# A change to a kernel

A Trainium2 kernel in raw Bass. Each change is traced through the code before it is run; then its result is given, and at the end why.

## The inputs

From the reference program:

~~~python
kernel_name = 'mk_flamingo_gated_d2_seqx_r8_0d108c'
~~~

The reference program's inputs, by name, type and shape:

~~~text
x: float32 [8, 128, 128]
ctx_512: float32 [8, 77, 64]
g_xattn: float32 [2]
g_ffn: float32 [2]
L0_xattn_Wq: float32 [128, 1024]
L0_xattn_Wk: float32 [64, 1024]
L0_xattn_Wv: float32 [64, 1024]
L0_xattn_Wo: float32 [1024, 128]
L0_xattn_bo: float32 [128]
L0_ffn_Wqkv: float32 [6, 128, 3072]
L0_ffn_q_scale: float32 [6, 64]
L0_ffn_k_scale: float32 [6, 64]
L0_ffn_Wo: float32 [6, 1024, 128]
L0_ffn_ln_g: float32 [6, 128]
L0_ffn_ln_b: float32 [6, 128]
L0_ffn_W1: float32 [6, 128, 682]
L0_ffn_b1: float32 [6, 682]
L0_ffn_W2: float32 [6, 341, 128]
L0_ffn_b2: float32 [6, 128]
L1_xattn_Wq: float32 [128, 128]
L1_xattn_bq: float32 [128]
L1_xattn_Wk: float32 [64, 128]
L1_xattn_bk: float32 [128]
L1_xattn_Wv: float32 [64, 128]
L1_xattn_bv: float32 [128]
L1_xattn_Wo: float32 [128, 128]
L1_xattn_bo: float32 [128]
L1_ffn_gate: float32 [128, 8]
L1_ffn_experts_w1: float32 [8, 128, 512]
L1_ffn_experts_w2: float32 [8, 512, 128]
L1_ffn_experts_w3: float32 [8, 128, 512]
~~~

## The kernel

This version passes the check below. Parts that the changes do not touch are left out, as marked.

~~~python
from contextlib import ExitStack
import numpy as np
import concourse.bass as bass
from concourse import mybir
F32 = mybir.dt.float32
F32R = mybir.dt.float32r
BF16 = mybir.dt.bfloat16
U32 = mybir.dt.uint32
ALU = mybir.AluOpType
ACT = mybir.ActivationFunctionType
AX = mybir.AxisListType
P = 128
B = 8
CTX = 77
CD = 64
H = 16
GH = 8
HD = 64
HC = 8
DEPTH = 6
F = 341
FC = (F + P - 1) // P
FR = F - (FC - 1) * P
E = 8
EH = 512
EC = EH // P
UNITS = 2 * B
# ... lines 28 to 30 left out
EPS = 1e-5
QKV = 3 * H * HD
CYCLES = UNITS * DEPTH // 4
A0 = 0
B0 = UNITS
C0 = UNITS * (1 + DEPTH)
def rotary_tables():
    half = np.arange(0, HD, 2, dtype=np.float32)
# ... lines 39 to 64 left out
def build(nc, t, out):
    ctx = ExitStack()
    with ctx:
        def sb(name, shape, dt=F32):
            return ctx.enter_context(nc.sbuf_tensor(name, shape, dt))
        def sem(name):
            return ctx.enter_context(nc.semaphore(name))
        ident = sb("ident", [P, P])
# ... lines 73 to 81 left out
        tgate = sb("tgate", [P, 4])
        bias_row = sb("bias_row", [P, 2, P])
        resid = sb("resid", [P, B, P])
        local = sb("local", [P, B, P])
        normed = sb("normed", [P, B, P])
        stats = sb("stats", [P, B, 6])
        moments = sb("moments", [P, B, 2])
        rstd = sb("rstd", [P, B])
# ... lines 90 to 101 left out
        xn_high, xn_low = (w[:, 4 * EH:6 * EH].rearrange("p (f n) -> p f n", f=2) for w in (w_high, w_low))
# ... lines 103 to 116 left out
        gate_w = sb("gate_w", [P, E])
# ... lines 118 to 120 left out
        x_parts = sb("x_parts", [P, 2, P], F32R)
# ... lines 122 to 124 left out
        safe_var = sb("safe_var", [P, B])
        minus_half = sb("minus_half", [P, 2 * GH])
# ... lines 127 to 133 left out
        ctx_stage = sb("ctx_stage", [P, 2, CTX])
        kc_t = sb("kc_t", [CD, 2, B * CTX])
        kc_heads = sb("kc_heads", [CD, 2, GH, CTX])
# ... lines 137 to 142 stand in the diff
        heads_out = sb("heads_out", [P, GH * HD])
        heads_t = sb("heads_t", [P, 4, P])
        pair_n = sb("pair_n", [P, 2, P])
# ... lines 146 to 153 left out
        silu = sb("silu", [P, 2, 4 * P])
# ... lines 155 to 162 left out
        ps = ctx.enter_context(nc.psum_tensor("ps", [P, 8, 512], F32))
        QK_BANK, S_BANK, T_BANK, V_BANK, O_BANK = 0, 2, 4, 6, 7
        LOADS = {"ident": 1, "const": 5, "x": 1, "ctx": 3, "wa": 4, "small": 4, "tab": 6, "wc": 8, "wqkv": 1, "wo_b": 1,
                 "ffn_in": 7, "ffn_out": 3, "up0": 2, "up1": 2, "down0": 1, "down1": 1}
        loaded = {n: sem("loaded_" + n) for n in LOADS}
        def landed(eng, name, times=1):
            eng.wait_ge(loaded[name], 16 * LOADS[name] * times)
        let_pass = sem("let_pass")
        def wait_alone(eng, semaphore, value):
            eng.wait_ge(semaphore, value)
            eng.sem_inc(let_pass, 1)
        const_ready = sem("const_ready")
        ones_ready = sem("ones_ready")
        tg_ready = sem("tg_ready")
        ln_var, sg_sb = sem("ln_var"), sem("sg_sb")
        prep_ps, prep_act, prep_dve = sem("prep_ps"), sem("prep_act"), sem("prep_dve")
        ln_stats, ln_mom, ln_rstd, ln_out = sem("ln_stats"), sem("ln_mom"), sem("ln_rstd"), sem("ln_out")
        resid_done = sem("resid_done")
        stage_ready = sem("stage_ready")
        stage_high = sem("stage_high")
        high_sb, low_sb, e_split = sem("high_sb"), sem("low_sb"), sem("e_split")
        xt_ps, xt_sb = sem("xt_ps"), sem("xt_sb")
        k_stage = sem("k_stage")
        qk_ps, v_ps, v_sb = sem("qk_ps"), sem("v_ps"), sem("v_sb")
        raw_sb, sq_sb, ss_sb, rn_sb, un_sb, rot_sb, ra_sb = (
            sem(n) for n in ("raw_sb", "sq_sb", "ss_sb", "rn_sb", "un_sb", "rot_sb", "ra_sb"))
        t_ps, t_sb = sem("t_ps"), sem("t_sb")
        s_ps, max_sb, sub_sb, p_sb = (sem(n) for n in ("s_ps", "max_sb", "sub_sb", "p_sb"))
        pt_ps, pt_sb, pv_ps, rs_sb, o_sb = (sem(n) for n in ("pt_ps", "pt_sb", "pv_ps", "rs_sb", "o_sb"))
        ot_ps, ot_sb, y_ps, y_sb = (sem(n) for n in ("ot_ps", "ot_sb", "y_ps", "y_sb"))
        sh_ps, sh_sb, fs_sb, fm_sb, fv_sb, fr_sb, fn_sb, fx_ps, fx_sb, fg_ps, fc_sb, fa_ps, fg_sb, fh_sb, fy_ps, fy_sb = (
# ... lines 194 to 199 stand in the diff
        table_back = sem("table_back")
        stored = sem("stored")
        def slots(eng, slot):
            def pair(b, lo, hi, nxt):
                for g in range(2):
                    slot(b, g, lambda d, g=g: lo <= g + d <= hi, nxt)
            pair(0, 0, 9, True)
            pair(1, -2, 9, True)
            with eng.Fori(2, B - 1) as b:
# ... lines 209 to 228 left out
        LN_C, LN_D = 2, 3
        block = ctx.enter_context(nc.Block())
        @block.sync
        def _(sp):
# ... lines 233 to 252 left out
            for k, name in enumerate(("L0_ffn_q_scale", "L0_ffn_k_scale")):
                rows = t[name].rearrange("l d -> (l d)").partition_broadcast(P).rearrange("p (l d) -> p l d", l=DEPTH)
                load(rot_tab[:, :, k, 0, :], rows, "tab")
                for a in range(2):
                    half = HD // 2
# ... lines 258 to 330 left out
            sp.wait_ge(ey_sb, 2 * E)
            sp.dma_start(out.rearrange("b s d -> s b d"), resid[:]).then_inc(stored, 16)
            sp.wait_ge(stored, 16)
        @block.tensor
        def _(pe):
            def prepare():
# ... lines 337 to 345 left out
                for b in range(B):
                    tr = pe.transpose(ps[:, 4 + b // 4, (b % 4) * CTX:(b % 4) * CTX + CTX],
                                      ctx_twice[:, b, :, :], ident[0:CTX, 0:CTX])
                tr.then_inc(prep_ps, 1)
                pe.wait_ge(prep_act, 2)
                for h in range(H):
                    r = slice(HD * (h % 2), HD * (h % 2) + HD)
                    pe.matmul(ps[:, 6 + h % 2, (h // 2) * CD:(h // 2) * CD + CD], wq_t[r, h // 2, :],
                              wkv_t[r, 0, h // 2, :], start=True, stop=True)
                for h in range(H):
                    r = slice(HD * (h % 2), HD * (h % 2) + HD)
# ... lines 357 to 369 stand in the diff
                mm.then_inc(prep_ps, 1)
            def transpose_x(count, parts):
                pe.wait_ge(stage_ready, count)
                for k in range(parts):
                    src = x_stage[:] if parts == 1 else x_stages[:, k, :].bitcast(F32)
                    tr = pe.transpose(ps[:, T_BANK, k * P:k * P + P], src, ident[:])
# ... lines 376 to 393 left out
            def weigh_values(keys, width, value):
                for at in range(GH):
                    mm = pe.matmul(ps[:, V_BANK + at // 4, (at % 4) * width:(at % 4) * width + width],
                                   probs_t[0:keys, at, :], value(at), start=True, stop=True)
                mm.then_inc(pv_ps, 1)
            def cross_attention(kind, n0, b0):
                hd = HC if kind == "C" else HD
                def slot(b, g, has, nxt):
                    n = n0 + 2 * b + g
                    if has(0):
                        if g == 0:
                            pe.wait_ge(xt_sb, 2 * (b0 + b + 1))
                        if has(-2):
                            pe.wait_ge(t_sb, n - 1)
                        if has(-4):
                            pe.wait_ge(y_sb, n - 3)
                        if kind == "A":
                            for j in range(4):
                                h = g * GH + 2 * j
                                mm = pe.matmul(ps[:, QK_BANK + g, j * P:j * P + P], w_qk[:, h:h + 2, :], x_t[:],
                                               start=True, stop=True)
                        else:
                            mm = pe.matmul(ps[0:CD, QK_BANK + g, 0:P], wq_c[:, g * CD:g * CD + CD], x_t[:],
                                           start=True, stop=True)
                        mm.then_inc(t_ps, 1)
                    if has(-2):
                        pe.wait_ge(p_sb, n - 1)
# ... lines 421 to 426 stand in the diff
                        pe.wait_ge(t_sb, n)
                        pe.wait_ge(k_stage, n if kind == "A" else n - C0 + UNITS)
# ... lines 429 to 431 left out
                        for j in range(4):
                            for k in range(2):
                                r = slice(HD * k, HD * k + HD)
                                if kind == "A":
                                    mm = pe.matmul(ps[:, S_BANK + k, j * CTX:(j + 1) * CTX], qk_t[r, j, :],
                                                   ctx_stage[r, gs, :], start=True, stop=True)
                        if kind == "C":
                            for k in range(2):
                                mm = pe.matmul(ps[:, S_BANK + k, 0:4 * CTX], qk_t[0:CD, 0, :],
                                               kc_heads[:, gs, 4 * k:4 * k + 4, :], start=True, stop=True)
                        mm.then_inc(s_ps, 1)
                    if has(-3):
# ... lines 444 to 446 left out
                        if kind == "C":
                            mm = pe.matmul(o, heads_t[0:CD, 0, :], wo_c[:, gy, :], start=True, stop=True)
                        else:
                            for j in range(4):
                                mm = pe.matmul(o, heads_t[:, j, :], w_vo[:, 4 * gy + j, :], start=(j == 0), stop=(j == 3))
                        mm.then_inc(y_ps, 1)
# ... lines 453 to 468 left out
            def local_layers():
                def slot(c, s, has, ff, nxt, more):
# ... lines 471 to 530 left out
                    if has(-1):
# ... lines 532 to 539 left out
                        elif ff(-2):
                            done, each = ((fx_sb, 1), (fc_sb, 2), (fh_sb, FC))[s - 1]
# ... lines 542 to 544 left out
                        for j in range(4):
                            for k in range(2):
                                r = slice(HD * k, HD * k + HD)
                                mm = pe.matmul(ps[:, S_BANK + k, j * P:(j + 1) * P], qk_t[r, j, :], qk_t[r, 4 + j, :],
# ... lines 549 to 564 left out
                def feed_forward(c, s, ff):
                    if s == 0 and ff(-3):
# ... lines 567 to 569 left out
                        for b in range(2):
                            o = ps[:, S_BANK + 1, b * P:b * P + P]
                            for k in range(FC):
                                w = P if k < FC - 1 else FR + 1
                                mm = pe.matmul(o, pair_hid[0:w, k, b * P:b * P + P], w2_b[0:w, k, :],
                                               start=(k == 0), stop=(k == FC - 1))
                        mm.then_inc(fy_ps, 1)
# ... lines 577 to 579 left out
                    if s == 0:
                        pe.wait_ge(y_sb, B0 + 4 * (c - 1))
                        for b in range(2):
                            mm = pe.matmul(ps[:, S_BANK, b * CD:b * CD + CD], down[:],
                                           local[:, bass.ds(b_in + b, 1), CD:P], start=True, stop=True)
                        mm.then_inc(sh_ps, 1)
# ... lines 586 to 590 left out
                    if s >= 2:
                        off, ready = ((F, fg_ps), (0, fa_ps))[s - 2]
# ... lines 593 to 596 left out
                        for k in range(FC):
                            w = P if k < FC - 1 else FR
                            mm = pe.matmul(ps[0:w, S_BANK + k // 2, (k % 2) * 2 * P:(k % 2 + 1) * 2 * P],
                                           w1_b[:, off + k * P:off + k * P + w], pair_t[:], start=True, stop=True)
                        mm.then_inc(ready, 1)
# ... lines 602 to 622 stand in the diff
                            pe.wait_ge(eg_sb, q - 1)
                            pe.wait_ge(eh_sb, q - 1)
                        for j, done in enumerate((eg_ps, eu_ps)):
                            product(ps[:, 2 * j + c % 2, :], up_high[:, k, j, c * P:c * P + P],
                                    up_low[:, k, j, c * P:c * P + P], xn_high[:, hf, :], xn_low[:, hf, :])\
                                .then_inc(done, 1)
                def down_proj(e, k, hf, first):
                    s = 2 * e + hf
                    if hf == 0:
                        pe.wait_ge(loaded[f"down{k}"], (e - k) * 8 + 16)
                    pe.wait_ge(eh_sb, (s + 1) * EC)
                    if not first:
                        pe.wait_ge(ey_sb, s - 1)
                    for b in range(4):
                        for c in range(EC):
                            mm = pe.matmul(ps[:, 4 + hf, b * P:b * P + P], hidden[:, hf, c, b * P:b * P + P],
                                           w_down[:, k, c, :], start=(c == 0), stop=(c == EC - 1))
                    mm.then_inc(ey_ps, 1)
                def expert_pair(e, first, last):
                    for k in range(2):
                        for hf in range(2):
                            s = 2 * k + hf
                            if not (last and s == 3):
# ... lines 646 to 652 stand in the diff
                expert_pair(E - 2, False, True)
            prepare()
# ... lines 655 to 661 stand in the diff
            local_layers()
            cross_attention("C", C0, B + B * DEPTH)
            experts()
        @block.scalar
        def _(act):
            def prepare():
                landed(act, "small")
                act.activation(tgate[:], gates[:], ACT.Tanh).then_inc(tg_ready, 1)
# ... lines 670 to 680 left out
            def prepare_second():
                act.wait_ge(prep_ps, 3)
                landed(act, "wc")
                for g in range(2):
                    act.activation(kc_t[:, g, :].rearrange("p (a c) -> p a c", a=2),
                                   ps[0:CD, 2 + 2 * g:4 + 2 * g, 0:4 * CTX], ACT.Identity,
                                   bias=bqk_c[:, 1, g:g + 1]).then_inc(prep_act, 1)
            def upper_weights(l, g):
                act.wait_ge(loaded["wqkv"], 16 * l + 16)
                act.activation(weight_groups(w_high)[:, g], weight_groups(raw)[:, g], ACT.Copy).then_inc(high_sb, 1)
            def copy_x(count, shift):
# ... lines 692 to 694 left out
                dst = x_parts[:] if shift else x_t[:].unsqueeze(1)
# ... lines 696 to 717 left out
            def cross_attention(kind, n0, b0):
                def slot(b, g, has, nxt):
                    n = n0 + 2 * b + g
                    if has(-1):
                        act.wait_ge(t_ps, n)
                        if has(-2):
                            act.wait_ge(s_ps, n - 1)
                        gq = (g - 1) % 2
                        if kind == "A":
                            act.activation(qk_t[:, 0:4, :].rearrange("p c n -> p (c n)"), ps[:, QK_BANK + gq, :],
                                           ACT.Copy).then_inc(t_sb, 1)
                        else:
                            act.activation(qk_t[0:CD, 0, :], ps[0:CD, QK_BANK + gq, 0:P], ACT.Identity,
                                           bias=bq_scaled[:, gq:gq + 1], scale=HC ** -0.5).then_inc(t_sb, 1)
                    if has(-2):
                        exponent(n - 2, has, CTX)
                    if has(-3):
                        copy_heads(n - 3, has, kind == "A")
                    if has(-2):
                        copy_probs(n - 2, has, CTX)
                    if g == 1 and nxt:
                        copy_x(b0 + b + 2, 0)
                    if kind == "A" and isinstance(b, int) and b == B - 1:
                        upper_weights(0, g)
                copy_x(b0 + 1, 0)
                slots(act, slot)
            def local_layers():
                def slot(c, s, has, ff, nxt, more):
# ... lines 746 to 769 left out
                    if has(-1):
# ... lines 771 to 773 left out
                        act.activation(qk_t[:].rearrange("p (a c) n -> p a (c n)", a=2),
                                       ps[:, QK_BANK:QK_BANK + 2, :], ACT.Copy).then_inc(t_sb, 1)
# ... lines 776 to 782 left out
                    if s == 2 and ff(-2):
# ... lines 784 to 788 left out
                        if ff(-3):
                            act.wait_ge(table_back, c - 2)
                        act.activation(table_call[:], tgate[:, 0:1], ACT.Exp).then_inc(table_back, 1)
# ... lines 792 to 810 stand in the diff
            local_layers()
            cross_attention("C", C0, B + B * DEPTH)
# ... lines 813 to 826 stand in the diff
                    if kind == "A":
                        pool.tensor_copy(ctx_stage[:, g, :], ctx_t[:, bass.ds(b, 1), :].rearrange("p a c -> p (a c)"))\
                            .then_inc(k_stage, 1)
                    else:
                        src = kc_t[:, g, bass.ds(b * CTX, CTX)].unsqueeze(1).to_broadcast([CD, GH, CTX])
                        pool.tensor_tensor(kc_heads[:, g, :, :], src,
                                           head_of[:].unsqueeze(2).to_broadcast([CD, GH, CTX]), ALU.mult)\
                            .then_inc(k_stage, 1)
                slots(pool, slot)
            def local_units():
                def slot(c, s, has, ff, nxt, more):
                    m = 4 * c + s
                    half = HD // 2
# ... lines 840 to 843 left out
                    if has(0):
# ... lines 845 to 847 left out
                        pool.tensor_tensor(rot_cos[:], raw_qk[:], table(0, 0, HD), ALU.mult).then_inc(rot_sb, 1)
                        for a in range(2):
                            other = half * (1 - a)
                            pool.tensor_tensor(rot_sin[:, :, :, half * a:half * a + half],
                                               raw_qk[:, :, :, other:other + half], table(1, half * a, half),
                                               ALU.mult).then_inc(rot_sb, 1)
                    if s == 0 and ff(-2):
                        wait_alone(pool, fm_sb, 2 * (c - 1))
                        pool.tensor_scalar(pair_var[:], pair_mom[:, :, 1], EPS, None, ALU.add).then_inc(fv_sb, 1)
                        wait_alone(pool, fv_sb, c - 1)
                        pool.tensor_tensor(pair_rstd[:], pair_var[:], minus_half[:, 0:2], ALU.pow).then_inc(fr_sb, 1)
                    if has(0):
                        wait_alone(pool, ss_sb, m + 1)
                        if has(-1):
                            wait_alone(pool, un_sb, m)
# ... lines 863 to 868 stand in the diff
            pool.memset(vc_ones[:, :, :, HC:HC + 1], 1.0).then_inc(ones_ready, 1)
# ... lines 870 to 896 stand in the diff
                dve.tensor_copy(high, whole).then_inc(done, 1)
                dve.wait_ge(done, before + 1)
                dve.tensor_tensor(low, whole, high.bitcast(F32), ALU.subtract).then_inc(done, 1)
            def lower_weights(l, g):
                high, low, whole = (weight_groups(w)[:, g] for w in (w_high, w_low, raw))
                dve.wait_ge(high_sb, 2 * l + g + 1)
                dve.tensor_tensor(low, whole, high.bitcast(F32), ALU.subtract).then_inc(low_sb, 1)
# ... lines 904 to 918 left out
            def divide_heads(n, has, hd):
                if hd == HD:
                    heads = [ps[:, V_BANK:V_BANK + 2, 0:4 * (hd + 1)].rearrange("p a (h d) -> p a h d", h=4)]
                else:
                    row = GH * (hd + 1)
                    heads = []
                    for a in range(2):
                        first = 4 * a * (hd + 1)
# ... lines 927 to 945 left out
            def subtract_max(n, has, keys):
# ... lines 947 to 951 left out
                if has(-3):
                    dve.wait_ge(p_sb, n)
# ... lines 954 to 960 stand in the diff
                    if has(-3):
                        divide_heads(n - 3, has, hd)
                    if g == 1 and nxt:
                        stage(src, b + 1, b0 + b + 1)
                    if has(-1):
                        subtract_max(n - 1, lambda d: has(d + 1), CTX)
                    if has(-3):
                        dve.wait_ge(y_ps, n - 2)
                        if has(-4):
                            dve.wait_ge(y_sb, n - 3)
                        k = 0 if kind == "A" else 1
# ... lines 972 to 984 stand in the diff
                    b_now, _ = in_layer(c)
                    b_last, _ = in_layer(c - 1) if has(-4) else (0, 0)
                    if has(-3):
                        divide_heads(n - 3, has, HD)
                    if has(-1):
                        dve.wait_ge(rn_sb, m)
                        dve.wait_ge(ra_sb, m)
                        dve.tensor_tensor(turned[:], turned[:], rnorm[:].rearrange("p (a h) -> p a h", a=2)
                                          .unsqueeze(3).to_broadcast([P, 2, GH, HD]), ALU.mult).then_inc(un_sb, 1)
# ... lines 994 to 998 left out
                    if has(0):
# ... lines 1000 to 1002 left out
                        dve.tensor_reduce(sumsq[:], squares[:], AX.X, ALU.add).then_inc(ss_sb, 1)
                    if has(-3):
                        dve.wait_ge(y_ps, n - 2)
                        if has(-4):
                            dve.wait_ge(y_sb, n - 3)
                        x = local[:, bass.ds(b_now if s == 3 else b_last + (s + 1) // 2, 1), :]
                        dve.tensor_tensor(x, ps[:, V_BANK, 0:P].rearrange("p (a d) -> p a d", a=1), x, ALU.add)\
                           .then_inc(y_sb, 1)
                    if s == 1 and nxt:
                        stage_parts(b_now + 1, B + 2 * c + 1)
                    if s == 3 and nxt:
                        if ff(-3):
                            dve.wait_ge(fy_sb, c - 2)
                        stage_parts(in_layer(c + 1)[0], B + 2 * c + 2)
                    if has(0):
# ... lines 1018 to 1020 left out
                        dve.tensor_tensor(turned[:], rot_cos[:], rot_sin[:], ALU.add).then_inc(ra_sb, 1)
                    if has(-1):
                        subtract_max(n - 1, lambda d: has(d + 1), P)
                    if s == 0 and ff(-2):
                        dve.wait_ge(fr_sb, c - 1)
# ... lines 1026 to 1031 stand in the diff
                        x = local[:, bass.ds(in_layer(c - 3)[0], 2), :]
                        dve.tensor_tensor(x, ps[:, S_BANK + 1, 0:2 * P].rearrange("p (b d) -> p b d", b=2), x, ALU.add)\
                           .then_inc(fy_sb, 1)
# ... lines 1035 to 1037 left out
                    if s == 0:
                        x = local[:, bass.ds(b_in, 2), 0:CD]
                        dve.wait_ge(y_sb, B0 + 4 * (c - 1))
# ... lines 1041 to 1050 left out
                    if s == 1:
                        dve.wait_ge(loaded["ffn_in"], (l_in + 1) * (16 * LOADS["ffn_in"]))
                        dve.wait_ge(fx_ps, c - 1)
                        dve.tensor_scalar(pair_t[:], ps[:, S_BANK, 0:2 * P], ln_b[:, 0:1], ln_b[:, 1:2],
                                          ALU.mult, ALU.add).then_inc(fx_sb, 1)
# ... lines 1056 to 1062 left out
                    if s == 3:
                        dve.wait_ge(fa_ps, c - 1)
                        dve.wait_ge(fg_sb, FC * (c - 1))
                        for k in range(FC):
                            w = P if k < FC - 1 else FR
                            dve.scalar_tensor_tensor(pair_hid[0:w, k, :],
                                                     ps[0:w, S_BANK + k // 2, (k % 2) * 2 * P:(k % 2 + 1) * 2 * P],
# ... lines 1070 to 1080 stand in the diff
                    done[0] += 1
                    ins.then_inc(rt_own, 1)
                    return done[0]
                dve.wait_ge(lg_ps, 1)
                n = own(dve.tensor_copy(logits[:].rearrange("p b e -> p (b e)"), ps[:, 7, 0:B * E]))
                dve.wait_ge(rt_own, n)
                for b in range(B):
                    ins = dve.max(top[:, b, :], logits[:, b, :])
                n = own(ins)
                dve.wait_ge(rt_own, n)
                for b in range(B):
                    ins = dve.max_index(top_at[:, b, :], top[:, b, :], logits[:, b, :])
                n = own(ins)
                dve.wait_ge(rt_own, n)
                n = own(dve.tensor_tensor(pair_w[:, 0, :], top[:, :, 1], top[:, :, 0], ALU.subtract))
                n = own(dve.tensor_copy(top_atf[:], top_at[:]))
                dve.wait_ge(rt_act, 1)
                n = own(dve.tensor_scalar(pair_w[:, 2, :], pair_w[:, 1, :], 1.0, None, ALU.add))
                dve.wait_ge(rt_own, n)
                n = own(dve.reciprocal(pair_w[:, 2, :], pair_w[:, 2, :]))
                dve.wait_ge(rt_own, n)
                n = own(dve.tensor_scalar(pair_w[:, 2, :], pair_w[:, 2, :], tgate[:, 3:4], None, ALU.mult))
                dve.wait_ge(rt_own, n)
                n = own(dve.tensor_tensor(pair_w[:, 3, :], pair_w[:, 2, :], pair_w[:, 1, :], ALU.mult))
                dve.wait_ge(rt_own, n)
                for k in range(2):
                    for b in range(B):
                        ins = dve.tensor_scalar(tok_w[:, k, b, :], iota[:], top_atf[:, b, k:k + 1],
                                                pair_w[:, 2 + k, b:b + 1], ALU.is_equal, ALU.mult)
                n = own(ins)
# ... lines 1111 to 1123 stand in the diff
                        dve.tensor_tensor(hidden[:, hf, c, :], ps[:, 2 + c % 2, :], silu[:, c % 2, :], ALU.mult)\
                           .then_inc(eh_sb, 1)
                def weigh(e, k, hf, first):
                    s = 2 * e + hf
                    if hf == 0:
                        dve.tensor_copy(tok_we[:, k, :], tok_w[:, 2, :, bass.ds(e, 1)].rearrange("p b e -> p (b e)"))\
                           .then_inc(tokwe_sb, 1)
                        dve.wait_ge(tokwe_sb, e + 1)
                    dve.wait_ge(ey_ps, s + 1)
                    if not first:
                        dve.wait_ge(ey_sb, s - 1)
                    for b in range(4):
                        x = resid[:, 4 * hf + b, :]
                        ins = dve.scalar_tensor_tensor(x, ps[:, 4 + hf, b * P:b * P + P],
                                                       tok_we[:, k, 4 * hf + b:4 * hf + b + 1], x, ALU.mult, ALU.add)
                    ins.then_inc(ey_sb, 1)
                def expert_pair(e, first, last):
                    for k in range(2):
                        for hf in range(2):
                            s = 2 * k + hf
                            if not (last and s == 3):
                                multiply(e + (s + 1) // 2, (s + 1) % 2)
# ... lines 1146 to 1152 stand in the diff
                expert_pair(E - 2, False, True)
            def prepare_second():
                landed(dve, "wc")
                dve.tensor_scalar(bq_scaled[:], bqk_c[:, 0, :], HC ** -0.5, None, ALU.mult).then_inc(prep_dve, 1)
                dve.wait_ge(prep_ps, 4)
                dve.wait_ge(ones_ready, 4)
                dve.tensor_tensor(vc_ones[:, :, :, 0:HC].rearrange("p (a b) h d -> p a b h d", a=1)[:, 0],
# ... lines 1160 to 1166 stand in the diff
            dve.tensor_copy(mask16[:], mask_row[:].unsqueeze(1).to_broadcast([P, 4, P])).then_inc(const_ready, 1)
            dve.memset(pair_hid[:, FC - 1, :], 1.0).then_inc(const_ready, 1)
            landed(dve, "tab")
            dve.tensor_tensor(rot_tab[:].rearrange("p l a b d -> p l (a b d)"),
                              rot_tab[:].rearrange("p l a b d -> p l (a b d)"),
                              rot_base[:].rearrange("p a b d -> p (a b d)").unsqueeze(1)
                              .to_broadcast([P, DEPTH, 4 * HD]), ALU.mult).then_inc(const_ready, 1)
            dve.wait_ge(prep_ps, 1)
            dve.tensor_copy(ctx_t[:].rearrange("p (a b) c -> p a (b c)", a=2), ps[:, 4:6, 0:4 * CTX])\
# ... lines 1176 to 1198 stand in the diff
        "L0_ffn_W1", "L0_ffn_b1", "L0_ffn_W2", "L0_ffn_b2",
        "L1_xattn_Wq", "L1_xattn_bq", "L1_xattn_Wk", "L1_xattn_bk", "L1_xattn_Wv", "L1_xattn_bv",
        "L1_xattn_Wo", "L1_xattn_bo",
# ... lines 1202 to 1214 left out
~~~

## The check

Each version is built for the chip and then run in the instruction-level simulator with its race detector on. The run must end, and the outputs must be finite and agree with the reference within bounds. A version can fail by a data race, a semaphore race, a deadlock, NaN or inf, wrong values, a read of memory that it has not written, or a refusal by the build. The simulator fills memory that was never written with NaN and refuses most reads of bytes that still belong to an earlier tile. The race detector takes semaphore waits and drains, with what follows from them, as order. Queue order serves between TensorE's matmuls and transposes, except in the row-tile case below; on another engine it does not order a compute instruction's write after an earlier compute instruction's read, whatever the distance. It also counts as data races, when nothing orders them, two engines on one PSUM bank and 32-partition quadrant, reads included; two matmuls from different row tiles of one tiling mode into one bank and quadrant; and two Pool instructions in which different Q7 cores both read or both write the same 16 partitions, the cores being counted from each operand's start partition. A wait on an engine's compute instruction covers its earlier compute instructions. Most reads of SBUF or PSUM bytes last written under another tensor's name are refused, padding included.

## Change 1, to the kernel above

~~~diff
--- before.py
+++ after.py
@@ -137,6 +137,7 @@
         vc_ones = sb("vc_ones", [CTX, B, H, HC + 1])
         row_max = sb("row_max", [P, GH])
         shifted = sb("shifted", [P, GH, P])
+        x_router = shifted
         probs = sb("probs", [P, GH, P])
         probs_t = sb("probs_t", [P, GH, P])
         rsum = sb("rsum", [P, GH])
@@ -194,6 +195,7 @@
             sem(n) for n in ("sh_ps", "sh_sb", "fs_sb", "fm_sb", "fv_sb", "fr_sb", "fn_sb", "fx_ps", "fx_sb",
                              "fg_ps", "fc_sb", "fa_ps", "fg_sb", "fh_sb", "fy_ps", "fy_sb"))
         ex_ps, ex_sb = sem("ex_ps"), sem("ex_sb")
+        xr_sb = sem("xr_sb")
         lg_ps, rt_own, rt_act, tokwe_sb = (sem(n) for n in ("lg_ps", "rt_own", "rt_act", "tokwe_sb"))
         eg_ps, eu_ps, eg_sb, eh_sb, ey_ps, ey_sb = (
             sem(n) for n in ("eg_ps", "eu_ps", "eg_sb", "eh_sb", "ey_ps", "ey_sb"))
@@ -357,13 +359,14 @@
                     mm = pe.matmul(ps[r, h // 8, (h // 2 % 4) * P:(h // 2 % 4) * P + P], wkv_t[r, 1, h // 2, :],
                                    wo_a[r, h // 2, :], start=True, stop=True)
                 mm.then_inc(prep_ps, 1)
-            def prepare_second():
+            def second_keys():
                 landed(pe, "wc")
                 for g in range(2):
                     for k in range(2):
                         mm = pe.matmul(ps[0:CD, 2 + 2 * g + k, 0:4 * CTX], wkv_c[:, 0, g * CD:g * CD + CD],
                                        ctx_t[0:CD, 4 * k:4 * k + 4, :], start=True, stop=True)
                 mm.then_inc(prep_ps, 1)
+            def second_values():
                 for b in range(B):
                     mm = pe.matmul(ps[0:CTX, 6 + b // 4, (b % 4) * P:(b % 4) * P + P], ctx_t[0:CD, b, :],
                                    wkv_c[:, 1, :], start=True, stop=True)
@@ -421,6 +424,8 @@
                         if has(-3):
                             pe.wait_ge(pt_sb, n - 2)
                         transpose_probs(CTX)
+                    if kind == "A" and isinstance(b, int) and b == B + 1 and g == 0:
+                        second_keys()
                     if has(-3):
                         transpose_heads(n - 3, kind == "A")
                     if has(-1):
@@ -602,21 +607,22 @@
                 transpose_x(B + 1, 2)
                 local_slots(pe, slot)
             def experts():
-                for hf in range(2):
-                    pe.wait_ge(ln_out, B * LN_D + 4 * hf + 4)
+                def transpose_half(hf):
+                    pe.wait_ge(ln_out, 4 * (2 * LN_D + hf + 1))
                     for b in range(4):
                         tr = pe.transpose(ps[:, 6 + hf, b * P:b * P + P], normed[:, 4 * hf + b, :], ident[:])
                     tr.then_inc(ex_ps, 1)
-                pe.wait_ge(ex_sb, 4)
-                for b in range(B):
-                    for k, part in enumerate((xn_high, xn_low)):
-                        mm = pe.matmul(ps[:, 7, b * E:b * E + E],
-                                       part[:, b // 4, (b % 4) * P:(b % 4) * P + P].bitcast(F32),
-                                       gate_w[:], start=(k == 0), stop=(k == 1))
-                mm.then_inc(lg_ps, 1)
+                def router_logits():
+                    pe.wait_ge(xr_sb, 2)
+                    for b in range(B):
+                        mm = pe.matmul(ps[:, 7, b * E:b * E + E], x_router[:, b, :], gate_w[:],
+                                       start=True, stop=True)
+                    mm.then_inc(lg_ps, 1)
                 def up(e, k, hf, first):
                     if hf == 0:
                         pe.wait_ge(e_split, 2 * e + 2)
+                    if isinstance(e, int) and e == 0:
+                        pe.wait_ge(ex_sb, 2 * hf + 2)
                     for c in range(EC):
                         q = (2 * e + hf) * EC + c
                         if not (first and c < 2):
@@ -646,7 +652,10 @@
                                 ne = e + (s + 1) // 2
                                 up(ne, ((s + 1) // 2) % 2, (s + 1) % 2, False)
                             down_proj(e + k, k, hf, first and s < 2)
+                transpose_half(0)
                 up(0, 0, 0, True)
+                transpose_half(1)
+                router_logits()
                 expert_pair(0, True, False)
                 with pe.Fori(1, E // 2 - 1) as j:
                     expert_pair(2 * j, False, False)
@@ -655,7 +664,7 @@
             pe.wait_ge(prep_act, 4)
             pe.wait_ge(prep_dve, 1)
             cross_attention("A", A0, 0)
-            prepare_second()
+            second_values()
             pe.wait_ge(prep_act, 6)
             pe.wait_ge(prep_dve, 3)
             pe.wait_ge(const_ready, 5)
@@ -792,19 +801,27 @@
                 copy_x(B + 1, 1)
                 local_slots(act, slot)
             def experts():
+                def copy_half(hf):
+                    act.wait_ge(ex_ps, hf + 1)
+                    act.activation(x_router[:, 4 * hf:4 * hf + 4, :].rearrange("p b n -> p (b n)"),
+                                   ps[:, 6 + hf, :], ACT.Copy).then_inc(xr_sb, 1)
+                def gates_of(s0, first):
+                    for c in range(EC):
+                        q = s0 * EC + c
+                        act.wait_ge(eg_ps, q + 1)
+                        if not (first and c < 2):
+                            act.wait_ge(eh_sb, q - 1)
+                        act.activation(silu[:, c % 2, :], ps[:, c % 2, :], ACT.Silu).then_inc(eg_sb, 1)
+                copy_half(0)
+                gates_of(0, True)
+                copy_half(1)
                 act.wait_ge(rt_own, 4)
                 act.activation(pair_w[:, 1, :], pair_w[:, 0, :], ACT.Exp).then_inc(rt_act, 1)
-                def pair(e, first):
+                for s in range(1, 4):
+                    gates_of(s, False)
+                with act.Fori(1, E // 2) as j:
                     for s in range(4):
-                        for c in range(EC):
-                            q = (2 * e + s) * EC + c
-                            act.wait_ge(eg_ps, q + 1)
-                            if not (first and s == 0 and c < 2):
-                                act.wait_ge(eh_sb, q - 1)
-                            act.activation(silu[:, c % 2, :], ps[:, c % 2, :], ACT.Silu).then_inc(eg_sb, 1)
-                pair(0, True)
-                with act.Fori(1, E // 2) as j:
-                    pair(2 * j, False)
+                        gates_of(4 * j + s, False)
             prepare()
             cross_attention("A", A0, 0)
             prepare_second()
@@ -813,14 +830,17 @@
             experts()
         @block.gpsimd
         def _(pool):
-            def norm_scale(k):
-                wait_alone(pool, ln_mom, B * (k + 1))
-                pool.tensor_scalar(safe_var[:], moments[:, :, 1], EPS, None, ALU.add).then_inc(ln_var, 1)
-                wait_alone(pool, ln_var, k + 1)
-                pool.tensor_tensor(rstd[:], safe_var[:], minus_half[:, 0:B], ALU.pow).then_inc(ln_rstd, 1)
-            def stage_keys(kind, n0, k0):
+            def norm_scale(i):
+                half = slice(4 * (i % 2), 4 * (i % 2) + 4)
+                wait_alone(pool, ln_mom, 4 * (i + 1))
+                pool.tensor_scalar(safe_var[:, half], moments[:, half, 1], EPS, None, ALU.add).then_inc(ln_var, 1)
+                wait_alone(pool, ln_var, i + 1)
+                pool.tensor_tensor(rstd[:, half], safe_var[:, half], minus_half[:, 0:4], ALU.pow).then_inc(ln_rstd, 1)
+            def stage_keys(kind, n0, k0, after):
                 def slot(b, g, has, nxt):
                     if not has(0):
+                        if isinstance(b, int) and b == B and g == 0:
+                            norm_scale(2 * after)
                         return
                     if has(-2):
                         wait_alone(pool, s_ps, n0 + 2 * b + g - 1)
@@ -863,6 +883,8 @@
                         pool.tensor_scalar(safe_sq[:], sumsq[:], 1e-24, None, ALU.max).then_inc(sg_sb, 1)
                         wait_alone(pool, sg_sb, m + 1)
                         pool.tensor_tensor(rnorm[:], safe_sq[:], minus_half[:], ALU.pow).then_inc(rn_sb, 1)
+                    if isinstance(c, int) and c == CYCLES + 1 and s == 1:
+                        norm_scale(2 * LN_C)
                 local_slots(pool, slot)
             pool.memset(v_ones[:, :, :, :, HD:HD + 1], 1.0).then_inc(ones_ready, 1)
             pool.memset(ctx_ones[:, :, CD:CD + 1], 1.0).then_inc(ones_ready, 1)
@@ -870,27 +892,28 @@
             pool.memset(minus_half[:], -0.5).then_inc(ones_ready, 1)
             pool.wait_ge(ones_ready, 4)
             norm_scale(0)
+            norm_scale(1)
             pool.wait_ge(prep_dve, 1)
-            stage_keys("A", A0, 0)
-            norm_scale(1)
+            stage_keys("A", A0, 0, 1)
+            norm_scale(3)
             pool.wait_ge(const_ready, 5)
             local_units()
-            norm_scale(LN_C)
-            stage_keys("C", C0, UNITS)
-            norm_scale(LN_D)
+            norm_scale(2 * LN_C + 1)
+            stage_keys("C", C0, UNITS, LN_D)
+            norm_scale(2 * LN_D + 1)
         @block.vector
         def _(dve):
-            def layer_norm(k, src, dst, ready, meanwhile=lambda: None):
-                ready()
-                for b in range(B):
+            def measure(i, src):
+                ready = 4 * (i + 1)
+                for b in range(4 * (i % 2), 4 * (i % 2) + 4):
                     dve.bn_stats(stats[:, b, :], src[:, b, :]).then_inc(ln_stats, 1)
-                wait_alone(dve, ln_stats, B * (k + 1))
-                for b in range(B):
+                wait_alone(dve, ln_stats, ready)
+                for b in range(4 * (i % 2), 4 * (i % 2) + 4):
                     dve.bn_aggr(moments[:, b, :], stats[:, b, :]).then_inc(ln_mom, 1)
-                meanwhile()
-                dve.wait_ge(ln_mom, B * (k + 1))
-                dve.wait_ge(ln_rstd, k + 1)
-                for b in range(B):
+            def normalise(i, src, dst):
+                dve.wait_ge(ln_mom, 4 * (i + 1))
+                dve.wait_ge(ln_rstd, i + 1)
+                for b in range(4 * (i % 2), 4 * (i % 2) + 4):
                     dve.tensor_scalar(dst[:, b, :], src[:, b, :], moments[:, b, 0:1], rstd[:, b:b + 1],
                                       ALU.subtract, ALU.mult).then_inc(ln_out, 1)
             def split(high, low, whole, done, before):
@@ -954,7 +977,20 @@
                 dve.tensor_tensor(shifted[:, :, 0:keys].rearrange("p (a h) k -> p a h k", a=2), scores,
                                   row_max[:].rearrange("p (a h) -> p a h", a=2).unsqueeze(3)
                                   .to_broadcast([P, 2, 4, keys]), ALU.subtract).then_inc(sub_sb, 1)
-            def cross_attention(kind, n0, b0, src):
+            def half_of(x, i):
+                return x[:, 4 * (i % 2):4 * (i % 2) + 4, :]
+            def add_bias(i):
+                k, done = (0, i - 1) if i < 2 * LN_C else (1, i - 1)
+                dve.scalar_tensor_tensor(half_of(resid, i), bias_row[:, k, :].unsqueeze(1).to_broadcast([P, 4, P]),
+                                         tgate[:, k:k + 1], half_of(resid, i), ALU.mult, ALU.add)\
+                   .then_inc(resid_done, 1)
+                dve.wait_ge(resid_done, done)
+            def add_local(i):
+                dve.scalar_tensor_tensor(half_of(resid, i), half_of(local, i), tgate[:, 2:3], half_of(resid, i),
+                                         ALU.mult, ALU.add).then_inc(resid_done, 1)
+                dve.wait_ge(resid_done, i - 1)
+            def cross_attention(kind, n0, b0, src, after, second):
+                after_dst = local if kind == "A" else normed
                 hd = HC if kind == "C" else HD
                 def slot(b, g, has, nxt):
                     n = n0 + 2 * b + g
@@ -972,13 +1008,22 @@
                         x = resid[:, bass.ds(b + (g - 3) // 2, 1), :]
                         dve.scalar_tensor_tensor(x, ps[:, QK_BANK + 1 - g, 0:P].rearrange("p (a d) -> p a d", a=1),
                                                  tgate[:, k:k + 1], x, ALU.mult, ALU.add).then_inc(y_sb, 1)
-                    if kind == "A" and isinstance(b, int) and b == B:
-                        lower_weights(0, g)
+                    if not isinstance(b, int) or b < B:
+                        return
+                    if kind == "A" and g == 0:
+                        lower_weights(0, b - B)
+                    if b == B and g == 1:
+                        dve.wait_ge(y_sb, n0 + UNITS // 2)
+                        add_bias(2 * after)
+                        measure(2 * after, resid)
+                    if b == B + 1 and g == 0:
+                        normalise(2 * after, resid, after_dst)
                 stage(src, 0, b0)
                 if kind == "C":
                     split_expert(0, 0)
+                second()
                 slots(dve, slot)
-            def local_layers():
+            def local_layers(second):
                 def slot(c, s, has, ff, nxt, more):
                     n = B0 + 4 * c + s
                     m = 4 * c + s
@@ -1026,6 +1071,12 @@
                         for b in range(2):
                             dve.tensor_scalar(pair_n[:, b, :], pair_n[:, b, :], pair_mom[:, b, 0:1],
                                               pair_rstd[:, b:b + 1], ALU.subtract, ALU.mult).then_inc(fn_sb, 1)
+                    if isinstance(c, int) and c == CYCLES + 1 and s == 1:
+                        dve.wait_ge(fy_sb, CYCLES - 2)
+                        add_local(2 * LN_C)
+                        measure(2 * LN_C, resid)
+                    if isinstance(c, int) and c == CYCLES + 1 and s == 2:
+                        normalise(2 * LN_C, resid, normed)
                 def feed_forward(c, s, ff):
                     if s == 0 and ff(-3):
                         dve.wait_ge(fy_ps, c - 2)
@@ -1070,11 +1121,8 @@
                                                      b1_b[0:w, 0, k:k + 1], gelu[0:w, k, :], ALU.add, ALU.mult)\
                                .then_inc(fh_sb, 1)
                 stage_parts(0, B)
+                second()
                 local_slots(dve, slot)
-            def add_bias(k, done):
-                dve.scalar_tensor_tensor(resid[:], bias_row[:, k, :].unsqueeze(1).to_broadcast([P, B, P]),
-                                         tgate[:, k:k + 1], resid[:], ALU.mult, ALU.add).then_inc(resid_done, 1)
-                dve.wait_ge(resid_done, done)
             def route():
                 done = [0]
                 def own(ins):
@@ -1111,13 +1159,13 @@
                 dve.wait_ge(rt_own, n)
                 n = own(dve.tensor_tensor(tok_w[:, 2, :, :], tok_w[:, 0, :, :], tok_w[:, 1, :, :], ALU.add))
                 dve.wait_ge(rt_own, n)
-            def experts():
-                for hf in range(2):
-                    dve.wait_ge(ex_ps, hf + 1)
-                    split(xn_high[:, hf, :], xn_low[:, hf, :], ps[:, 6 + hf, :], ex_sb, 2 * hf)
-                route()
-                def multiply(e, hf):
-                    for c in range(EC):
+            def experts(second_begin, second_end):
+                def two_parts(hf):
+                    dve.wait_ge(xr_sb, hf + 1)
+                    whole = x_router[:, 4 * hf:4 * hf + 4, :].rearrange("p b n -> p (b n)")
+                    split(xn_high[:, hf, :], xn_low[:, hf, :], whole, ex_sb, 2 * hf)
+                def multiply(e, hf, chunks=range(EC)):
+                    for c in chunks:
                         q = (2 * e + hf) * EC + c
                         dve.wait_ge(eu_ps, q + 1)
                         dve.wait_ge(eg_sb, q + 1)
@@ -1146,7 +1194,13 @@
                             if hf == 0 and not (last and k == 1):
                                 split_expert(e + k + 1, 1 - k)
                             weigh(e + k, k, hf, first and s < 2)
-                multiply(0, 0)
+                two_parts(0)
+                second_begin()
+                multiply(0, 0, range(2))
+                second_end()
+                multiply(0, 0, range(2, EC))
+                two_parts(1)
+                route()
                 expert_pair(0, True, False)
                 with dve.Fori(1, E // 2 - 1) as j:
                     expert_pair(2 * j, False, False)
@@ -1160,7 +1214,11 @@
                                   ps[0:CTX, 6:8, :].rearrange("p a (b h d) -> p (a b) h d", b=4, h=H),
                                   bv_c[:].rearrange("p (h d) -> p h d", h=H).unsqueeze(1).to_broadcast([CTX, B, H, HC]),
                                   ALU.add).then_inc(prep_dve, 1)
-            layer_norm(0, resid, normed, lambda: landed(dve, "x"))
+            landed(dve, "x")
+            for i in range(2):
+                measure(i, resid)
+            for i in range(2):
+                normalise(i, resid, normed)
             landed(dve, "const")
             landed(dve, "ident")
             dve.tensor_copy(ident16[:], ident[:]).then_inc(const_ready, 1)
@@ -1176,23 +1234,31 @@
                .then_inc(prep_dve, 1)
             dve.wait_ge(tg_ready, 1)
             dve.wait_ge(ln_out, B)
-            cross_attention("A", A0, 0, normed)
-            dve.wait_ge(y_sb, UNITS)
-            dve.tensor_scalar(x_parts[CD:P, :, 0:1], ident[CD:P, 0:2].unsqueeze(2), 0.0, None, ALU.mult).then_inc(const_ready, 1)
-            add_bias(0, 1)
-            layer_norm(1, resid, local, lambda: None, prepare_second)
-            dve.wait_ge(ln_out, 2 * B)
-            local_layers()
-            dve.wait_ge(fy_sb, CYCLES)
-            dve.scalar_tensor_tensor(resid[:], local[:], tgate[:, 2:3], resid[:], ALU.mult, ALU.add)\
-               .then_inc(resid_done, 1)
-            layer_norm(LN_C, resid, normed, lambda: dve.wait_ge(resid_done, 2))
-            dve.wait_ge(ln_out, B * (LN_C + 1))
-            cross_attention("C", C0, B + B * DEPTH, normed)
-            dve.wait_ge(y_sb, C0 + UNITS)
-            add_bias(1, 3)
-            layer_norm(LN_D, resid, normed, lambda: None)
-            experts()
+            cross_attention("A", A0, 0, normed, 1, lambda: None)
+            dve.tensor_scalar(x_parts[CD:P, :, 0:1], ident[CD:P, 0:2].unsqueeze(2), 0.0, None, ALU.mult)\
+               .then_inc(const_ready, 1)
+            def second_local():
+                dve.wait_ge(y_sb, UNITS)
+                add_bias(3)
+                measure(3, resid)
+                prepare_second()
+                normalise(3, resid, local)
+                dve.wait_ge(ln_out, 4 * 4)
+            dve.wait_ge(ln_out, 4 * 3)
+            local_layers(second_local)
+            def second_cross():
+                dve.wait_ge(fy_sb, CYCLES)
+                add_local(2 * LN_C + 1)
+                measure(2 * LN_C + 1, resid)
+                normalise(2 * LN_C + 1, resid, normed)
+                dve.wait_ge(ln_out, 4 * (2 * LN_C + 2))
+            dve.wait_ge(ln_out, 4 * (2 * LN_C + 1))
+            cross_attention("C", C0, B + B * DEPTH, normed, LN_D, second_cross)
+            def second_begin():
+                dve.wait_ge(y_sb, C0 + UNITS)
+                add_bias(2 * LN_D + 1)
+                measure(2 * LN_D + 1, resid)
+            experts(second_begin, lambda: normalise(2 * LN_D + 1, resid, normed))
 _INS = ["x", "ctx_512", "g_xattn", "g_ffn",
         "L0_xattn_Wq", "L0_xattn_Wk", "L0_xattn_Wv", "L0_xattn_Wo", "L0_xattn_bo",
         "L0_ffn_Wqkv", "L0_ffn_q_scale", "L0_ffn_k_scale", "L0_ffn_Wo", "L0_ffn_ln_g", "L0_ffn_ln_b",
~~~

### Trace

1. Hunks in order.
- `x_router = shifted`: a second Python name for the same [P,8,128] F32 tensor. New semaphore `xr_sb`.
- PE: `prepare_second` is split. `second_keys` (banks 2-5) moves into cross A at b=B+1, g=0, and `second_values` (banks 6-7) stays after it.
- PE experts: `transpose_half(0)`, `up(0,0,0)`, `transpose_half(1)`, `router_logits`, with `ex_sb` waits inside `up`.
- ACT experts: `copy_half` and `gates_of`.
- Pool: `norm_scale` works on halves, i=0..7.
- DVE: `measure`/`normalise` by half, `add_bias`/`add_local` by half, `lower_weights` moved, and expert order changed.

2. `second_keys`, slot n=18. Could banks 2-5 still be in use? Scores of unit 15 are written in slot 16. In slot 17 PE waits `p_sb` >= 16. `exponent` follows `sub_sb`, so DVE has finished with banks 2-3. Banks 4-5 hold the transposed probabilities of unit 15, which ACT copies with `pt_sb`. `transpose_heads(15)` in slot 18 needs `weigh_values(15)` to be earlier, and that reads `probs_t`, so it must follow `pt_sb` 16. The exact wait and the bank of `transpose_heads` are in left-out lines. `O_BANK` = 7 exists and has 512 columns, so nothing printed puts it in 4-5.

3. Counts of `prep_ps`: prepare 2, keys 3, values 4. ACT waits 3 and DVE waits 4, as needed. PE still waits `prep_act` 6 and `prep_dve` 3 before local layers. When the `wc` load is issued is left out. `second_values` writes banks 6-7 after the last y product, which needed the heads that DVE took from those banks.

4. LayerNorm counts. `measure(i)` brings `ln_stats` and `ln_mom` to 4(i+1); `norm_scale(i)` brings `ln_rstd` to i+1; `normalise(i)` brings `ln_out` to 4(i+1). Pool order is 0, 1, then 2 inside A, 3, then 4 inside local, 5, then 6 inside C, 7. DVE order is the same. The `ln_out` waits are 8, 12, 16, 20, 24 on DVE and 28, 32 on PE. All agree.

5. Does Pool meet i=2 without blocking something DVE needs? It is at b=8, g=0 where `has(0)` is false, so all 16 keys are staged. DVE measures in slot 17 and normalises in slot 18. No cycle. For i=4, Pool at (25,0) produces `fr_sb` 24, which DVE wants at (25,0); then both meet `ln_mom` 20 at (25,1), and DVE wants `ln_rstd` 5 at (25,2). This works too.

6. Reuse of halves. Pool's write of `safe_var` half 0 for i=2 follows its own read for i=0. It waits `ln_mom` 12, and DVE had waited `ln_rstd` 1 before that. DVE's write of `moments` half 0 for i=2 follows `dve.wait_ge(ln_out, B)`. For i=3, 8 was waited; for i=4, 12; for i=5, 16; for i=6, 20; for i=7, 24. `stats` is covered because `normalise` waits `ln_mom`. `norm_scale(0)` and `(1)` touch disjoint columns.

7. Is resid half 0 final in slot 17? Units 0..7 are batches 0..3, and the wait is `y_sb` >= n0+8, so 8 for A and 120 for C. The remaining y additions (units 14, 15) touch half 1. `second_local` waits `y_sb` 16 and `second_begin` waits 128 before half 1.

8. `resid_done`: increments for i=2..7 are numbers 1..6. Waits are i-1 = 1..6. Bias index k is 0 for i=2,3 and 1 for 6,7. Correct.

9. Local half 0 at (25,1). `fy_sb` at cycle c, s=0 becomes c-2 and updates the batches of cycle c-3. Last-layer cycles 20..23 hold batches 0,2,4,6 as pairs. Cycle 21 completes at c=24 with `fy_sb` 22, and the wait is CYCLES-2 = 22. No later writer touches batches 0..3. Slot (25,1) must be static, and `ff(-2)` for cycle 23 falls in cycle 25.

10. Local start. `stage_parts(0, B)` reads local[0], written by `normalise(2)` and covered by `ln_out` 12. Batches 4..7 are written before `local_slots`. The PE transpose of batch 7 read `x_stage`, while the local layers stage into `x_stages`; DVE waited `y_ps` 16 since. The removed `y_sb` wait before the `x_parts` write guarded resid, and nothing printed shares `x_parts`.

11. Start of C. `stage` and `split_expert(0,0)` now precede the wait `fy_sb` 24. Could w_high still be read by PE? DVE slot (26,0) waits `fy_ps` 24, the last local product, so PE is past it. normed 4..7 is complete at `ln_out` 24, before the slots.

12. `normalise(6)` overwrites normed[0:4] in slot 18 after `stage` read it. Those reads led through PE to `y_ps`, which DVE waited. Ordered.

13. `x_router`, written by ACT. The old reader of `shifted` is ACT's own exponent, and queue order does not cover that. PE waited `p_sb` of unit 15 before `transpose_half(0)`, and `copy_half(0)` waits `ex_ps` 1. This orders both the exponent and DVE's older write. All bytes of each half are written before reading, under one tensor name.

14. PE experts: `ln_out` 28 follows DVE's last y addition in slot 18, so banks 0-1 are free for `up`, and banks 2-3 and 6 as well. `up(0,0,0)` waits `ex_sb` 2; chunks 2, 3 wait `eh_sb` 1, 2. DVE's `multiply(0,0,range(2))` gives them after `second_begin`. `transpose_half(1)` waits 32, given by `second_end`. ACT finishes four gates (needing `eh_sb` 1, 2), then `ex_ps` 2, then `xr_sb` 2. DVE's chunks 2, 3 need only `eu_ps` and `eg_sb` 4. No circle.

15. Bank 7: transpose, ACT read, then `router_logits` after `xr_sb` 2, then the DVE read after `lg_ps`. No overlap. ACT reads bank 6, and PE's `up(0,0,0)` writes 0-3. Each logit column group is one start=True matmul of F32 with F32, K=128, into disjoint columns; bit clearing harms none as nothing accumulates. The value equals the former high plus low sum.

16. `route`: fourth increment is the subtract, after the logits chain; ACT waits `rt_own` 4 after `copy_half(1)`. PE's next `up(0,0,1)` waits `ex_sb` 4 from `two_parts(1)`, already before `route`. Gate index 4j+s equals the former 2e+s with e=2j, and s=1..3 covers the rest of pair 0.

17. `weigh` later writes resid halves that `normalise(6)` and `(7)` read. `ln_out` 32 leads to PE, `ex_ps` 2, `xr_sb` 2, which DVE waits. `lower_weights` 0 and 1 run once each at b=8 and 9, after ACT's `high_sb` 1 and 2. Operand forms of the `x_router` accesses are legal: contiguous slices, SBUF sources, one PSUM input for ACT.

18. Forecast: nothing printed fails. The riskiest new access is `second_keys` into banks 4-5 inside cross A, closed by the `pt_sb` chain that `weigh_values(15)` needs; next is `x_router` over `shifted`, closed by `act.wait_ge(ex_ps, hf + 1)`. The remaining doubt lies in left-out waits of the sync queue. A pass is expected.

Verdict before the run: it passes the check (chance of passing: 84 in 100).

### Result

The version passed the check.

## Why change 1 passed

A near version failed with a data race:

~~~text
PsumBankConflict: PSUM bank conflict (core 0): Activation READ(ps) and the earlier DVE READ(ps) both use PSUM bank 6, partitions 0-31, and nothing orders them: the earlier instruction is DVE instruction #1544 and engine Activation is only synchronized with DVE instructions through #1542.
Prior Instruction I-8655 : DVE TensorCopy wait:S[ex_ps]>=1 out=[dt.float32r@w_high_set+2048:[[3072, 128], [1, 512]]] in=[dt.float32@ps_set+3072:[[4096, 128], [1, 512]]]  update:S[ex_sb]++1
[cut]
~~~

From that version to this one (the hunks that bear on the fault; 5 others are left out):

~~~diff
--- before.py
+++ after.py
@@ -612,5 +615,4 @@
                 def router_logits():
                     pe.wait_ge(xr_sb, 2)
-                    pe.wait_ge(ex_sb, 4)
                     for b in range(B):
                         mm = pe.matmul(ps[:, 7, b * E:b * E + E], x_router[:, b, :], gate_w[:],
@@ -620,6 +622,6 @@
                     if hf == 0:
                         pe.wait_ge(e_split, 2 * e + 2)
-                    if first:
-                        pe.wait_ge(ex_sb, 2)
+                    if isinstance(e, int) and e == 0:
+                        pe.wait_ge(ex_sb, 2 * hf + 2)
                     for c in range(EC):
                         q = (2 * e + hf) * EC + c
@@ -1157,6 +1162,7 @@
             def experts(second_begin, second_end):
                 def two_parts(hf):
-                    dve.wait_ge(ex_ps, hf + 1)
-                    split(xn_high[:, hf, :], xn_low[:, hf, :], ps[:, 6 + hf, :], ex_sb, 2 * hf)
+                    dve.wait_ge(xr_sb, hf + 1)
+                    whole = x_router[:, 4 * hf:4 * hf + 4, :].rearrange("p b n -> p (b n)")
+                    split(xn_high[:, hf, :], xn_low[:, hf, :], whole, ex_sb, 2 * hf)
                 def multiply(e, hf, chunks=range(EC)):
                     for c in chunks:
~~~

The near version broke on PSUM bank 6 at the start of `experts`. In the near version both engines read the transposes. ACT's `copy_half` read `ps[:, 6 + hf, :]` after `act.wait_ge(ex_ps, hf + 1)`, and DVE's `two_parts` split the same bank after `dve.wait_ge(ex_ps, hf + 1)`. One PE increment released both. The message prints that DVE TensorCopy with `wait:S[ex_ps]>=1`, input at `ps_set+3072`, which is 6 × 512. Activation was synchronized with DVE only through #1542, and the read is #1544.

The rule comes from the check, and the Trainium skill's PSUM page agrees: two engines in one bank and quadrant collide, reads included.

Here `dve.wait_ge(xr_sb, hf + 1)` and `whole = x_router[...]` make ACT the only reader of the transposes. DVE takes its two parts from SBUF after ACT's copy has completed.

The waits moved with the read. `router_logits` overwrites bank 7, which DVE no longer reads at that point, so `pe.wait_ge(xr_sb, 2)` suffices. The dropped `ex_sb` 4 wait had also covered `up(0, 0, 1)`. `pe.wait_ge(ex_sb, 2 * hf + 2)` now supplies 4 there.

On a chip. No chip run of this version is shown, and a pass in the simulator leaves that open.

The trace in hindsight. The forecast was right. Steps 14, 15 and 17 decided it: they follow ACT's read of bank 6, the `xr_sb` 2 wait before bank 7 is rewritten, and the DVE wait on `xr_sb`. The trace never asked whether DVE and ACT both read bank 6, and step 18 ranked `second_keys` as the riskiest access.
Step 7 holds. In slot 17 `dve.wait_ge(y_sb, n - 3)` has covered the units through 13, so 14 and 15 are the additions not yet known complete. Unit 14 is issued before `add_bias` and unit 15 after it, and both touch only half 1.
Step 2 rested on left-out lines for `weigh_values(15)` and the bank of `transpose_heads`, and step 9 guessed at `ff`. The pass settles these doubts for the simulator only.

To carry over. When a change adds a second engine's read of a PSUM bank, check that the two reads are ordered and not merely both released by the producer's increment. When a wait is dropped, look for later instructions that it also covered.
